# A change to a kernel

A Trainium2 kernel in raw Bass. Each change is traced through the code before it is run; then its result is given, and at the end why.

## The inputs

From the reference program:

~~~python
kernel_name = 'mk_gnn_preln_d4_gnn_r8_62d817'
~~~

The reference program's inputs, by name, type and shape:

~~~text
x: float32 [6250, 128]
src: int32 [106250]
dst: int32 [106250]
edge_type_4: int32 [106250]
edge_weight: float32 [106250]
L0_gnn_weight: float32 [128, 128]
L0_gnn_bias: float32 [128, 1]
L1_gnn_W: float32 [128, 128]
L1_gnn_att_src: float32 [4, 32]
L1_gnn_att_dst: float32 [4, 32]
L1_gnn_bias: float32 [128]
L2_gnn_WAl: float32 [4, 128, 128]
L2_gnn_WAr: float32 [4, 128, 128]
L2_gnn_bA: float32 [4, 128]
L2_gnn_WBl: float32 [4, 128, 128]
L2_gnn_WBr: float32 [4, 128, 128]
L2_gnn_bB: float32 [4, 128]
L2_gnn_Wlin: float32 [1024, 128]
L2_gnn_blin: float32 [128]
L3_gnn_W1: float32 [128, 128]
L3_gnn_b1: float32 [128]
L3_gnn_gamma1: float32 [128]
L3_gnn_beta1: float32 [128]
L3_gnn_W2: float32 [128, 128]
L3_gnn_b2: float32 [128]
L3_gnn_gamma2: float32 [128]
L3_gnn_beta2: float32 [128]
~~~

## The kernel

This version passes the check below. Parts that the changes do not touch are left out, as marked.

~~~python
import numpy as np
import concourse.bass as bass
from concourse import mybir
from contextlib import ExitStack
F32 = mybir.dt.float32
I32 = mybir.dt.int32
I16 = mybir.dt.int16
BF16 = mybir.dt.bfloat16
ALU = mybir.AluOpType
ACT = mybir.ActivationFunctionType
AX = mybir.AxisListType
P = 128
class Steps:
    def __init__(self, eng, sem):
        self.eng, self.sem, self.n = eng, sem, 0
    def __call__(self, ins):
        ins.then_inc(self.sem, 1)
        self.n = self.n + 1
        hold(self.eng, self.sem, self.n)
def hold(eng, sem, value):
    eng.wait_ge(sem, value)
def hold_here(eng, sem, value):
    eng.wait_ge(sem, value)
    eng.nop(nofuse=True)
def program(nc, x, src, dst, etype, weight, w0, b0, w1, att_src, att_dst, b1,
            wal, war, ba, wbl, wbr, bb, wlin, blin,
            g1w, g1b, g1gamma, g1beta, g2w, g2b, g2gamma, g2beta, out):
    N, D = x.shape
    E = src.shape[0]
    NT4 = wal.shape[0]
    HEADS, DH = att_src.shape
    NB = -(-N // P)
    LASTN = N - (NB - 1) * P
    GB = 7
    NG = NB // GB
    assert NG * GB == NB
    CT = 4
    RING = 4
    RP, RK = 104, 8
    NT = RP * RK
    NCH = NT // CT
    NIT = NCH // RING
    assert NT * P >= E and NCH % RING == 0
    CE = CT * P
    FULLT = E // P
    TAILE = E - FULLT * P
    LASTK = FULLT - (RK - 1) * RP
    XW = D + HEADS
    MIN_NORM = 1e-15
    MAXNORM = float(np.float32(1.0) - np.float32(0.004))
    CLIP = float(np.float32(1.0 - 1e-7))
    EPS = 1e-5
    BIG = 1e30
    FAR = 2.0 ** 50
    LIF_T = 25
    SLOTS = 4
    REGS = 4
    assert NB % SLOTS == 1
    BUCKETS = NIT
    assert NB <= BUCKETS - 2
    BATCH = 16
    EARLY = 6 * BATCH
    MIDDLE = EARLY + 21 * BATCH
    assert NT % (2 * BATCH) == 0
    NBP = NB + 1
    NP3 = 3
    def dram(name, shape, dt=F32):
        return nc.dram_tensor(name, shape, dt, kind="Internal").ap()
# ... lines 69 to 77 left out
    with ctx:
        def sb(name, shape, dt=F32):
            return ctx.enter_context(nc.sbuf_tensor(name, shape, dt))
        def sem(name):
            return ctx.enter_context(nc.semaphore(name))
        X = sb("X", [P, NB * D])
        H = sb("H", [P, NBP * D])
        T = sb("T", [P, NT * 2 * HEADS])
        ACC = sb("ACC", [P, NB * XW])
        EX = sb("EX", [P, NT * HEADS])
        IOTA = sb("IOTA", [P, NBP * P], I16)
# ... lines 89 to 91 left out
        SRCF = sb("SRCF", [P, NT])
        KEYF = sb("KEYF", [P, NT])
        DSTF = sb("DSTF", [P, NT])
        WF = sb("WF", [P, NT])
        PB = sb("PB", [P, NBP])
        IDENT = sb("IDENT", [P, P])
        LOWER = sb("LOWER", [P, P])
        RANGES = sb("RANGES", [1, REGS * NCH], I32)
        RANGES_SRC = sb("RANGES_SRC", [1, REGS * NCH], I32)
        REC = sb("REC", [P, 2 * NT])
        REC3 = REC[:, :].rearrange("p (t w) -> p t w", w=2)
        LIST_KEY, LIST_SRC = REC3[:, :, 0], REC3[:, :, 1]
        PLACE = sb("PLACE", [P, NT], I32)
        KCOL = sb("KCOL", [P, BUCKETS])
        CHUNK_AT = sb("CHUNK_AT", [P, 1])
        ONE = sb("ONE", [P, 1])
        SM = sb("SM", [P, 24 * NB])
        NODE = SM[:, 0:NB]
        DST2 = SM[:, 0:NT]
        AM = sb("AM", [P, NB * HEADS])
        AMP = sb("AMP", [P, NBP * NP3 * HEADS], BF16)
        DINV = sb("DINV", [P, NB])
        SRCI = sb("SRCI", [P, NT], I32)
        KEYI = KEYF[:, :].bitcast(I32)
        G = sb("GATHERED", [P, RING * CT * NP3 * D // 2])
        G3 = G[:, 0:RING * CT * XW].rearrange("p (t f) -> p t f", f=XW)
        GP3 = G[:, :].bitcast(BF16).rearrange("p (t f) -> p t f", f=NP3 * D)
        OH = sb("OH", [P, 2 * CT * P])
        OHB = OH[:, :].bitcast(BF16)
        EQ = sb("EQ", [P, CT * P])
        EQB = EQ[:, :].bitcast(BF16)
        SCR = sb("SCR", [P, CT * P])
        SCRB = SCR[:, :].bitcast(BF16)
        WSB = sb("WSB", [P, P], BF16)
        ROWI = sb("ROWI", [P, RING * CE], I16)
        HT = ROWI[:, 0:2 * GB * P].bitcast(F32)
        SMALL = sb("SMALL", [P, 64])
        AT_MORE = sb("AT_MORE", [P, CT * HEADS])
        W0T = sb("W0T", [P, D])
        W1X = sb("W1X", [P, D + 2 * HEADS])
        WG = sb("WG", [P, 2 * D])
        WL2 = sb("WL2", [P, (2 * NT4 + 1) * D])
        VEC = sb("VEC", [P, 9 * D])
        YROW, B1R, BXR, GB1, GG1, GE1, GB2, GG2, GE2 = (VEC[:, k * D:(k + 1) * D] for k in range(9))
        ATT = EQ[:, D:3 * D]
        ACB = ACC[:, :].bitcast(BF16)
        PS = ctx.enter_context(nc.psum_tensor("PS", [P, 8 * 512], F32))
        def bank(k, n=1):
            return PS[:, 512 * k:512 * (k + n)]
        RI = T[0:RP, 0:3 * RK * P].bitcast(I32)
        RF = H[0:RP, 0:4 * RK * P]
        RSZ = RK * P
        R16 = H[0:RP, 4 * RK * P:5 * RK * P].bitcast(I16)
        SAME, BEFORE, PLACEF, BUCKET = (EX[:, k * NT:(k + 1) * NT] for k in range(4))
        RANGEF_SRC = H[0:1, 0:4 * NCH]
        TOTALS, ALLS, STARTS, ONES = (H[:, 1024 + k * BUCKETS:1024 + (k + 1) * BUCKETS] for k in range(4))
        OFFSETS, AT_OR_BEFORE = (H[:, 1024 + k * BUCKETS:1024 + (k + 1) * BUCKETS] for k in (4, 5))
        SELF = H[:, 2048:2048 + NT]
        NB_STAGE, NB_HT = (ACC[:, 2048 + k * D:2048 + (k + 1) * D] for k in range(2))
        NB_TYPED = ACC[:, 0:NP3 * NT4 * D // 2].bitcast(BF16)
        NB_REST = ACC[:, 1024:1024 + NT4 * D]
        DR = ACC[0:RP, 0:2 * CE].bitcast(I32)
        WN = ACC[:, 2 * CE:2 * CE + 4 * NT4 * D]
        WT = ACC[:, 2 * CE + 4 * NT4 * D:2 * CE + 8 * NT4 * D]
        BROW = SCR[0:2 * NT4, 0:D]
        BCOL = SMALL[:, 0:2 * NT4]
        WLIN = T[:, 3 * RSZ:3 * RSZ + 2 * NT4 * D]
        W0N = EQ[:, 3 * D:4 * D]
        RANGEF = T[0:1, 4 * RSZ:4 * RSZ + 4 * NCH]
# ... lines 161 to 170 left out
        s_dve = sem("s_dve")
# ... lines 172 to 177 left out
        class Walk:
            def __init__(self, n, gathers=True, adds=True, rounds=0, gathered=None, like=None, joins=False):
                self.free = sem(f"free_{n}")
                self.turn = like.turn + 1 if like else 0
                self.rounds = rounds
                self.gathered = gathered or [sem(f"gathered_{n}_{u}") for u in range(RING if gathers or adds else 0)]
                if not adds:
                    return
                if joins:
                    self.joined, self.more_joined = sem(f"joined_{n}"), sem(f"more_joined_{n}")
                self.onehot = like.onehot if like else sem(f"onehot_{n}")
                self.sums = like.sums if like else sem(f"sums_{n}")
                self.added = sem(f"added_{n}")
                self.more_onehot = sem(f"more_onehot_{n}")
# ... lines 192 to 199 left out
        ROWS_BEFORE = {"g1": 0, "ga": NIT}
# ... lines 201 to 222 left out
        nb_high, nb_rest, nb_middle = sem("nb_high"), sem("nb_rest"), sem("nb_middle")
        lif = sem("lif")
        over_ready = sem("over_ready")
        spk_ready = sem("spk_ready")
        spk_counted = sem("spk_counted")
        counts_out = sem("counts_out")
        class Dense:
            def __init__(self, n, product=True):
                self.stage = sem(f"dense_stage_{n}")
                self.tr = sem(f"dense_tr_{n}")
                if product:
                    self.ht = sem(f"dense_ht_{n}")
                    self.mm = sem(f"dense_mm_{n}")
                self.out = sem(f"dense_out_{n}")
        c_term = sem("c_term")
        c_out = sem("c_out")
        typed_made = sem("typed_made")
        typed_stored = [sem(f"typed_stored_{k}") for k in range(SLOTS)]
# ... lines 241 to 248 left out
        N_LOADS = 39
# ... lines 250 to 253 left out
            def read(c, p=0, table=RANGES):
                eng.load(regs[p], table[0:1, bass.ds(c * REGS, REGS)])
                for k in range(2):
                    eng.reg_alu(counts[p][k], regs[p][k], 0, ALU.max)
            def values(p, names):
                return [eng.snap(r, min_val=0, max_val=b) for r, b in zip(counts[p] + regs[p][2:], names)]
            def block_values(p):
                return values(p, (NB, NB * NCH, NB - 1))
            def blocks(c, table=RANGES):
                read(c, 0, table)
                return block_values(0)
            def others(p):
                return eng.If_ne(counts[p][0], 0)
            return read, blocks, block_values, others
        def within(a, limit):
            return nc.s_assert_within(a, 0, limit - 1, skip_runtime_bounds_check_because="the chunk "
                                      "table's counts end at the chunk's highest node")
        def spread(a, n=D):
            k = a.shape[1]
            return a.rearrange("p (k o) -> p k o", o=1).to_broadcast([P, k, n])
        def over(a, k):
            f = a.shape[1]
            return a.rearrange("p (o f) -> p o f", o=1).to_broadcast([P, k, f])
        def typed_stage(k):
            return G[:, k * NT4 * D:(k + 1) * NT4 * D]
        def nb_part(i):
            return NB_TYPED.rearrange("p (t i f) -> p t i f", t=NT4, i=NP3)[:, :, i, :]
        def by_type(a):
            return a.rearrange("p (t f) -> p t f", t=NT4)
        JOINED = [EQ[:, k * D:(k + 1) * D] for k in range(3)]
        def small(k):
            return SM[:, k * NB:(k + 1) * NB]
        STAGE = G[:, 0:GB * D]
        def onehot(p, t=0, n=1, of=OH):
            return of[:, (p * CT + t) * P:(p * CT + t + n) * P]
        def group(a, g):
            return a[:, g * GB:(g + 1) * GB, :]
        def product(g, t, F, c0=0, c1=None):
            at = (2 + 3 * (g % 2) + t // 3) * 512 + (t % 3) * F
            return PS[:, at + c0:at + (F if c1 is None else c1)]
        def group_of(k, g):
            return small(k)[:, g * GB:(g + 1) * GB]
        VX = T[:, 0:RING * CT * XW].rearrange("p (t f) -> p t f", f=XW)
        Z = T[:, RING * CT * XW:RING * CT * XW + NT * HEADS]
        A_DST = EX[:, 0:NT * HEADS]
        RUN = RK * P
        DST16 = ACC[0:RP, 0:RUN // 2].bitcast(I16)
        DSTL = ACC[0:RP, RUN // 2:RUN // 2 + RUN]
        RESET = ACC[0:RP, 2 * RUN:3 * RUN + 1]
        FIRSTS, LASTS = (ACC[0:RP, (3 + k) * RUN + 8:(4 + k) * RUN + 8] for k in range(2))
        MAXL = [H[0:RP, h * RUN:(h + 1) * RUN] for h in range(HEADS)]
        ENDS = SMALL[0:RP, 0:4 * HEADS]
        CARRY = SMALL[0:RP, 4 * HEADS:6 * HEADS]
        ENDS_ROW = EQ[0:HEADS, 0:4 * RP]
        CARRY_ROW = SCR[0:HEADS, 0:2 * RP]
        ROW_SCRATCH = SCR[0:HEADS, 2 * RP:4 * RP]
        def z_chunk(c):
            return Z[:, bass.ds(c * CT * HEADS, CT * HEADS)].rearrange("p (t h) -> p t h", h=HEADS)
        def z_runs(h):
            return Z.rearrange("q (p k h) -> q h k p", k=RK, h=HEADS)[:, h, :, :]
        def runs_bank(h):
            return PS[:, 1024 * h:1024 * (h + 1)].rearrange("q (b f) -> q b f", b=2)[:, :, 0:4 * RP] \
                .rearrange("q b (k p) -> q b k p", p=RP)
        MEM = [ACC[:, k * GB * D:(k + 1) * GB * D] for k in range(2)]
        NEG = ACC[:, 2 * GB * D:3 * GB * D]
        OVER = [ACC[:, k * GB * D:(k + 1) * GB * D] for k in (3, 4)]
        SPK = [ACB[:, k * GB * D:(k + 1) * GB * D] for k in (10, 11)]
        IDB = WSB[:, :]
        TURNED, NODE_TERM = (PS[:, 1024 * k:1024 * k + GB * D] for k in (1, 2))
        SPIKES = PS[:, 0:1024].rearrange("p (a f) -> p a f", a=2)[:, :, 0:GB * D // 2]
        SQ_T = (H[:, 0:NB * D], T[:, 0:NB * D], ACT.Square)
        requests = {
            "before_l0": [SQ_T,
                          (small(0), small(1), ACT.Sqrt),
                          (T[:, 0:NB * D], H[:, 0:NB * D], ACT.Square),
                          (small(2), small(3), ACT.Sqrt),
                          (SMALL[:, 41:42], SMALL[:, 40:41], ACT.Sqrt),
                          (SMALL[:, 43:44], SMALL[:, 42:43], ACT.Tanh)],
            "l0": [(H[:, 0:NB * D], T[:, 0:NB * D], ACT.Square),
                   (small(4), small(5), ACT.Sqrt),
                   (small(10), small(11), ACT.Ln),
# ... lines 335 to 350 left out
        def _(sp):
            def bcast(dst_, src_):
                n = src_.shape[0]
                sp.dma_start(dst_, src_.rearrange("(o n) -> o n", o=1).to_broadcast([P, n])).then_inc(s_in, 16)
            def load(dst_, src_):
                sp.dma_start(dst_, src_).then_inc(s_in, 16)
            sp.wait_ge(s_pad, 3)
            full = (RK - 1) * RP * P
            for k, a in enumerate((src, dst, etype, weight)):
                rows = RI[:, k * RSZ:(k + 1) * RSZ] if k < 3 else RF[:, 3 * RSZ:4 * RSZ]
                load(rows[:, 0:(RK - 1) * P].rearrange("p (k e) -> p k e", e=P),
                     a[0:full].rearrange("(k p e) -> p k e", p=RP, e=P))
# ... lines 363 to 401 left out
            def store_groups(name, table, rows):
                for g in range(NG):
                    sp.wait_ge(n_out, norms[name] * NG + g + 1)
                    sp.dma_start(table[g * GB * P:(g + 1) * GB * P, :].rearrange("(b p) f -> p b f", p=P),
                                 group(rows, g)).then_inc(s_stored, 16)
# ... lines 407 to 417 left out
            def edge_row(c, u):
                hold(sp, walks["ga"].free, c + 1)
                sp.dma_start(ROWI[:, u * CE:(u + 1) * CE],
                             dst_rows[bass.ds(c * CE, CE)].rearrange("(o e) -> o e", o=1)
                             .to_broadcast([P, CE])).then_inc(row_in[u], 16)
            wk = walks["g1"]
            def keep_rows(i, last_):
                for u in range(RING):
                    c = RING * i + u
                    if not (last_ and u >= 1):
                        edge_row(c + 3, (u + 3) % RING)
                    hold(sp, wk.gathered[u], 16 * CT * (i + 1))
                    sp.dma_start(gat_rows[bass.ds(c, 1)].rearrange("o p f -> p (o f)"),
                                 G[:, u * CT * XW:(u + 1) * CT * XW]).then_inc(kept[u], 16)
# ... lines 432 to 482 left out
            def walk(name, table, width, rows, rows_at=G3):
                wk = walks[name]
                for c in range(NCH):
                    u = c % RING
                    pool.wait_ge(wk.free, c + 1)
                    for t in range(CT):
                        pool.indirect_dma_start(out=rows_at[:, u * CT + t, 0:width], out_offset=None, in_=table,
                                                in_offset=bass.IndirectOffsetOnAxis(
                                                    ap=rows[:, c * CT + t:c * CT + t + 1], axis=0),
                                                ).then_inc(wk.gathered[u], 16)
            pool.wait_ge(s_stored, 16)
            walk("l0", row_tabs[0], D, SRCI)
            def scatter(tiles):
                for t in tiles:
                    turn, k = divmod(t // BATCH, 2)
                    if t % BATCH == 0 and turn:
                        pool.wait_ge(listed[k], turn * (16 * BATCH))
                    pool.indirect_dma_start(out=list_dram,
                                            out_offset=bass.IndirectOffsetOnAxis(ap=PLACE[:, t:t + 1], axis=0),
                                            in_=REC[:, 2 * t:2 * t + 2], in_offset=None).then_inc(listed[k], 16)
# ... lines 503 to 519 left out
        def _(pe):
# ... lines 521 to 579 left out
            def sums(rows, ready, k, p, onehots_):
                pe.wait_ge(ready, k + 1)
                for t in range(CT):
                    r = rows(t)
                    last = mm(bank(p)[:, 0:r.shape[1]], onehot(p, t, 1, onehots_), r, start=(t == 0), stop=(t == CT - 1))
                return last
            def aggregate(name, rows_ready, rows, table=RANGES, parts=((NIT, None, None),), sets=1, onehots_=OH):
                wk = walks[name]
                emptied = wk.added if onehots_ is OH else wk.joined
                def chunk(i, u, beside):
                    c = RING * i + u
# ... lines 591 to 611 left out
            def gathered(name):
                return lambda i, u: hold(pe, walks[name].gathered[u], 16 * CT * (i + (walks[name].rounds * NIT + 1)))
            def gathered_row(u, t):
                return G3[:, u * CT + t, 0:D]
            def gathered_parts(u, t):
                return GP3[:, u * CT + t, :]
            dense("l0", 1, W0T[:, :])
            def bucket_starts():
                pe.wait_ge(totals_ready, 1)
                mm(bank(2)[:, 0:BUCKETS], LOWER[:, :], TOTALS, start=True, stop=True)
                mm(bank(3)[:, 0:BUCKETS], ONE[:, :].to_broadcast([P, P]), TOTALS,
                   start=True, stop=True).then_inc(offsets_ready, 1)
# ... lines 624 to 626 left out
            AW = NP3 * HEADS
            def spread_block(k, onehots_, b):
                for t in range(CT):
                    last = mm(bank(k)[:, t * AW:(t + 1) * AW], onehots_[:, t * P:(t + 1) * P],
                              AMP[:, bass.ds(b * AW, AW)], start=True, stop=True)
                return last
            def spread_chunk(c, u):
                p = u % 2
                read(c, 0)
                more, before, first = block_values(0)
                hold(pe, scored, c + 1)
                hold(pe, ot_ready, c + 2)
                spread_block(2 + p, EQB[:, p * CE:(p + 1) * CE], first).then_inc(adm_ready, 1)
                with others(0):
                    with pe.Fori(0, more) as w:
                        hold(pe, more_ot_ready, before + w + 2)
                        hold(pe, more_scored, 2 * (before + w) + 1)
                        spread_block(4, SCRB[:, 0:CE], within(first + w + 1, NB)).then_inc(more_adm_ready, 1)
# ... lines 645 to 663 left out
            for h in range(HEADS):
                pe.wait_ge(max_made, h + 1)
                for k in range(RK):
                    last = nc.tensor.transpose(runs_bank(h)[:, k // 4, k % 4, :], MAXL[h][:, k * P:(k + 1) * P],
                                               IDENT[0:RP, 0:RP])
                last.then_inc(max_turned, 1)
            aggregate("gb", lambda i, u: hold(pe, v_made, RING * i + (u + 1 + RING)),
                      lambda u, t: VX[:, u * CT + t, :])
            def typed_beside(g, t):
                k = norms["l2"]
                if t == 8:
                    pe.wait_ge(n_normed, k * NG + g + 1)
                    for b in range(GB):
                        last = nc.tensor.transpose(TURNED[:, b * P:(b + 1) * P], H3[:, g * GB + b, :], IDENT[:, :])
                    last.then_inc(dn.tr, 1)
                if t == 11:
                    pe.wait_ge(dn.ht, (k + 1) * NG + g + 1)
                    if g:
                        pe.wait_ge(c_out, g)
                    for b in range(GB):
                        last = mm(NODE_TERM[:, b * D:(b + 1) * D], HT[:, b * P:(b + 1) * P],
                                  WL2[:, NT4 * D:(NT4 + 1) * D], start=True, stop=True)
                    last.then_inc(c_term, 1)
                if 12 <= t < 12 + GB:
                    b = t - 12
                    n = g * GB + b
                    if n > 1:
                        pe.wait_ge(typed_made, n - 1)
                    last = mm(bank(6 + n % 2), HT[:, b * P:(b + 1) * P], WL2[:, 0:NT4 * D], start=True, stop=True)
                    last.then_inc(typed_mm, 1)
                    if b == GB - 1:
                        pe.sem_inc(dn.mm, 1)
            for g in range(NG):
                pe.wait_ge(counts_out, g + 1)
                for t in range(LIF_T):
                    pe.wait_ge(spk_ready, g * LIF_T + (t + 3))
                    for k in range(2):
                        last = mm(SPIKES[:, k, :], IDB, SPK[t % 2][:, k * (GB * D // 2):(k + 1) * (GB * D // 2)],
                                  start=(t == 0), stop=(t == LIF_T - 1))
                    last.then_inc(spk_counted, 1)
                    if g:
                        typed_beside(g - 1, t)
            for t in range(LIF_T):
                typed_beside(NG - 1, t)
            def typed_b(i, u):
                if u == 0:
                    hold(pe, nb_staged, i + 1)
                    hold(pe, nb_ht, i + 1)
                    nc.tensor.transpose(bank(2)[:, 0:P], NB_STAGE, IDENT[:, :]).then_inc(nb_turned, 1)
                if u == 1:
                    hold(pe, nb_ht, i + 2)
                    hold(pe, nb_rest, i + 1)
                    mm(bank(3), NB_HT, WL2[:, (NT4 + 1) * D:(2 * NT4 + 1) * D], start=True, stop=True).then_inc(nb_mm, 1)
# ... lines 717 to 723 left out
        def _(act):
            asked = [0]
            def answer(out_, in_, fn, **kw):
                asked[0] += 1
                act.wait_ge(s_ask, asked[0])
                nc.scalar.activation(out_, in_, fn, **kw).then_inc(s_act, 1)
            def dense(dn, before, count):
                def stage(g):
                    cols_ = slice(0, GB * D) if isinstance(g, int) else bass.ds(g * GB * D, GB * D)
                    nc.scalar.activation(STAGE, H[:, cols_], ACT.Copy).then_inc(dn.stage, 1)
                def transposed(g):
                    hold(act, dn.tr, g + (before * NG + 1))
                    nc.scalar.activation(HT[:, :], PS[:, 0:GB * D], ACT.Copy).then_inc(dn.ht, 1)
# ... lines 737 to 742 left out
            def norm_groups(name, out_rows=None, scaled=False, relu=False):
                k = norms[name]
                def scale_rows(g):
                    if g < NG:
                        for b in range(g * GB, (g + 1) * GB):
                            last = nc.scalar.activation(H3[:, b, :], T3[:, b, :], ACT.Copy, scale=DINV[:, b:b + 1])
                        last.then_inc(n_biased, 1)
# ... lines 750 to 752 left out
                for step in range(NG + 3):
# ... lines 754 to 763 left out
                    g = step - 2
                    if out_rows and 0 <= g < NG:
                        act.wait_ge(dn.tr, (k + 1) * NG + g + 1)
                        act.wait_ge(dn.mm, (k + 1) * NG + g)
                        nc.scalar.activation(HT[:, :], PS[:, 0:GB * D], ACT.Relu if relu else ACT.Copy).then_inc(dn.ht, 1)
                    g = step - 3
                    if out_rows and 0 <= g < NG:
                        act.wait_ge(dn.mm, (k + 1) * NG + g + 1)
                        out_rows(g).then_inc(n_out, 1)
            def attention_rows(g):
                F = D + 2 * HEADS
                for c0, c1, dest in ((0, XW, A3), (XW, F, AM[:, :].rearrange("p (b k) -> p b k", k=HEADS))):
                    at = (2 + 3 * (g % 2)) * 512
                    six = PS[:, at:at + 1024].rearrange("p (a f) -> p a f", a=2)[:, :, 0:3 * F] \
                        .rearrange("p a (b f) -> p a b f", f=F)[:, :, :, c0:c1]
                    nc.scalar.activation(dest[:, g * GB:g * GB + 6, :].rearrange("p (a b) f -> p a b f", a=2), six, ACT.Copy)
                    last = nc.scalar.activation(dest[:, g * GB + 6, :], product(g, 6, F, c0, c1), ACT.Copy)
                return last
            def scaled_rows(g):
                for t in range(GB):
                    last = nc.scalar.activation(T3[:, g * GB + t, :], product(g, t, D), ACT.Copy,
                                                scale=DINV[:, g * GB + t:g * GB + t + 1])
                return last
# ... lines 787 to 804 left out
            def onehot_rows(c, u, rows):
# ... lines 806 to 811 left out
                nc.scalar.activation(SCRB[:, CE:2 * CE], ROWI[:, u * CE:(u + 1) * CE], ACT.Abs,
                                     bias=NODE[:, bass.ds(first, 1)], scale=float(FAR)).then_inc(far_made, 1)
                hold(act, far_made, c + 1)
                hold(act, adm_ready, c + 1)
                nc.scalar.activation(EQB[:, p * CE:(p + 1) * CE], SCRB[:, CE:2 * CE], ACT.Relu,
                                     bias=ONE[:, :], scale=-1.0).then_inc(ot_ready, 1)
                with others(0):
                    hold(act, ot_ready, c + 2)
                    with act.Fori(0, more) as w:
                        hold(act, more_ot_ready, before + w + 1)
                        nc.scalar.activation(SCRB[:, CE:2 * CE], ROWI[:, u * CE:(u + 1) * CE], ACT.Abs,
                                             bias=NODE[:, bass.ds(within(first + w + 1, NB), 1)],
                                             scale=float(FAR)).then_inc(more_far_made, 1)
                        hold(act, more_far_made, before + w + 1)
                        hold(act, more_adm_ready, before + w + 1)
                        nc.scalar.activation(SCRB[:, 0:CE], SCRB[:, CE:2 * CE], ACT.Relu,
                                             bias=ONE[:, :], scale=-1.0).then_inc(more_ot_ready, 1)
                hold(act, ot_ready, c + 2)
                hold(act, more_ot_ready, before + more + 1)
                act.nop(nofuse=True).then_inc(walks["ga"].free, 1)
            def beside_scores(i, last_):
                for u in range(RING):
                    c = RING * i + u
                    if not (last_ and u >= 1):
                        onehot_rows(c + 3, (u + 3) % RING, 16 * (i + (1 if u == 0 else 2)))
            for u in range(3):
                onehot_rows(u, u, 16)
# ... lines 839 to 847 left out
            def spike(n, t):
                act.wait_ge(over_ready, n + 3)
                act.wait_ge(spk_counted, n + (1 if t else 2))
                nc.scalar.activation(SPK[t % 2], OVER[t % 2], ACT.Sign).then_inc(spk_ready, 1)
            def typed_beside(g, t):
                k = norms["l2"]
                if t == 2:
                    act.wait_ge(n_centered, k * NG + g + 1)
                    nc.scalar.activation(group(H3, g), group(T3, g), ACT.Square).then_inc(n_squared, 1)
                if t == 5:
                    act.wait_ge(n_var, k * NG + g + 1)
                    nc.scalar.activation(group_of(0, g), group_of(1, g), ACT.Sqrt).then_inc(n_std, 1)
                if t == 10:
                    act.wait_ge(dn.tr, (k + 1) * NG + g + 1)
                    act.wait_ge(dn.mm, (k + 1) * NG + g)
                    nc.scalar.activation(HT[:, :], TURNED, ACT.Copy).then_inc(dn.ht, 1)
                if 14 <= t < 14 + GB:
                    n = g * GB + t - 14
                    act.wait_ge(typed_mm, n + 1)
                    if n >= SLOTS:
                        act.wait_ge(typed_stored[n % SLOTS], 16 * (n // SLOTS))
                    nc.scalar.activation(typed_stage(n % SLOTS), bank(6 + n % 2), ACT.Copy).then_inc(typed_made, 1)
                    if t == 14 + GB - 1:
                        act.sem_inc(n_out, 1)
            for g in range(NG):
                for t in range(LIF_T):
                    n = g * LIF_T + t
                    act.wait_ge(lif, g * (4 * LIF_T + 1) + (4 + 4 * t))
                    act.wait_ge(spk_ready, n + (1 if t else 2))
                    nc.scalar.activation(OVER[t % 2], MEM[t % 2], ACT.Relu, bias=SMALL[:, 49:50]).then_inc(over_ready, 1)
                    if t:
                        spike(n - 1, t - 1)
                    if g:
                        typed_beside(g - 1, t)
                spike(g * LIF_T + (LIF_T - 1), LIF_T - 1)
            for t in range(LIF_T):
                typed_beside(NG - 1, t)
            def typed_b(i, u):
                if u == 0:
                    hold(act, nb_turned, i + 1)
                    nc.scalar.activation(NB_STAGE, H[:, bass.ds(i * D, D)], ACT.Copy).then_inc(nb_staged, 1)
                if u == 1:
# ... lines 890 to 906 left out
        def _(dve):
# ... lines 908 to 910 left out
            def ask():
                asks[0] += 1
                dve.sem_inc(s_ask, 1)
                dve.wait_ge(s_act, asks[0])
            def tt(o, a, b, op):
                step(v.tensor_tensor(o, a, b, op))
            def ts(o, a, s1, s2=None, op0=ALU.mult, op1=None):
                step(v.tensor_scalar(o, a, s1, s2, op0, op1) if op1 is not None
                     else v.tensor_scalar(o, a, s1, None, op0))
            def stt(o, a, s, b, op0, op1):
                step(v.scalar_tensor_tensor(out=o, in0=a, scalar=s, in1=b, op0=op0, op1=op1))
            def total(o, a, op=ALU.add):
                step(v.tensor_reduce(o, a, axis=AX.X, op=op))
# ... lines 924 to 943 left out
            step(v.tensor_copy(two[:, 0, :], SMALL[0:RP, 14:16]))
            tt(two[:, 1, :], SMALL[0:RP, 12:14], SMALL[0:RP, 14:16], ALU.subtract)
            dve.sem_inc(s_pair, 1)
            dve.wait_ge(s_cols, 1)
            def columns(a):
                return PS[:, 1024 * a:1024 * (a + 1)].rearrange("p (b f) -> p b f", b=2)[:, :, 0:4 * RP]
            def cols(t):
                return t[:, :].rearrange("p (b f) -> p b f", b=2)
# ... lines 952 to 973 left out
            def chunk_table(rows, table):
                first, count_, one, cum = (rows[:, m * NCH:(m + 1) * NCH] for m in range(4))
                PI = table[:, :].rearrange("p (c k) -> p k c", k=REGS)
                step(v.memset(one, 1.0))
                step(v.memset(table[:, :], 0))
                step(v.tensor_copy(PI[:, 0, :], count_))
                step(v.tensor_tensor_scan(cum, one, count_, 0.0, ALU.mult, ALU.add))
                tt(cum, cum, count_, ALU.subtract)
                step(v.tensor_copy(PI[:, 1, :], cum))
                step(v.tensor_copy(PI[:, 2, :], first))
# ... lines 984 to 986 left out
            def split(source, scratch, parts):
                step(v.tensor_copy(parts[0], source))
                tt(scratch, source, parts[0], ALU.subtract)
                step(v.tensor_copy(parts[1], scratch))
                tt(parts[2], scratch, parts[1], ALU.subtract)
            def norm_relu(gamma=None, beta=None, relu=True, source=X, result=H):
# ... lines 993 to 1003 left out
                else:
# ... lines 1005 to 1007 left out
                    if relu:
                        ts(R3, R3, 0.0, None, ALU.max)
            def norm_groups(name, source, bias=None, gamma=None, beta=None, add_to=None):
                k = norms[name]
                def center(g):
                    if bias is not None:
                        dve.wait_ge(n_biased, (k - norms["l3b"]) * NG + g + 1)
                        tt(group(source, g), group(source, g), over(bias, GB), ALU.add)
                    total(group_of(0, g), group(source, g))
                    ts(group_of(0, g), group_of(0, g), -1.0 / D)
                    tt(group(T3, g), group(source, g), spread(group_of(0, g)), ALU.add)
                    dve.sem_inc(n_centered, 1)
                def variance(g):
                    dve.wait_ge(n_squared, k * NG + g + 1)
                    total(group_of(1, g), group(H3, g))
                    ts(group_of(1, g), group_of(1, g), 1.0 / D, EPS, ALU.mult, ALU.add)
                    dve.sem_inc(n_var, 1)
                def normed(g):
                    dve.wait_ge(n_std, k * NG + g + 1)
                    step(v.reciprocal(group_of(0, g), group_of(0, g)))
                    if gamma is None:
                        stt(group(H3, g), group(T3, g), 0.0, spread(group_of(0, g)), ALU.max, ALU.mult)
                    else:
                        tt(group(T3, g), group(T3, g), spread(group_of(0, g)), ALU.mult)
                        tt(group(T3, g), group(T3, g), over(gamma, GB), ALU.mult)
                        tt(group(H3, g), group(T3, g), over(beta, GB), ALU.add)
                    if add_to is not None:
                        tt(group(add_to, g), group(add_to, g), group(H3, g), ALU.add)
                    dve.sem_inc(n_normed, 1)
# ... lines 1037 to 1069 left out
            def onehots(c, b, p, weights=None, column=DSTF, of=OH):
                if weights is None:
                    return v.tensor_tensor(onehot(p, 0, CT, of).rearrange("p (t w) -> p t w", t=CT),
                                           IOTA[:, bass.ds(b * P, P)].rearrange("p (o w) -> p o w", o=1)
                                           .to_broadcast([P, CT, P]),
                                           column[:, bass.ds(c * CT, CT)].rearrange("p (t o) -> p t o", o=1)
                                           .to_broadcast([P, CT, P]), ALU.is_equal)
                for t in range(CT):
                    last = v.tensor_scalar(onehot(p, t), IOTA[:, bass.ds(b * P, P)], DSTF[:, bass.ds(c * CT + t, 1)],
                                           weights[:, bass.ds(c * CT + t, 1)], ALU.is_equal, ALU.mult)
                return last
            def all_added(wk, banks, table):
                dve.wait_ge(wk.added, NCH + banks)
                more, before, first = blocks(NCH - 1, table)
                hold(dve, wk.more_added, before + more + 1)
            def aggregate(name, result, F, weights=None, ahead=None, column=DSTF, table=RANGES,
# ... lines 1086 to 1088 left out
                def add(b, p):
                    dest = result(b)
                    return v.tensor_tensor(dest, dest, bank(p)[:, 0:F], ALU.add)
                def join(p, k):
                    return v.tensor_reduce(JOINED[k], bank(p)[:, 0:NP3 * F].rearrange("p (i f) -> p f i", i=NP3),
                                           axis=AX.X, op=ALU.add)
                def add_joined(b, k):
                    dest = result(b)
                    return v.tensor_tensor(dest, dest, JOINED[k], ALU.add)
                def chunks(i, last_, beside=None):
                    ahead_values = None
                    for u in range(RING):
# ... lines 1101 to 1114 left out
                        hold(dve, wk.added, c + 2)
                        (add_joined(first, p) if joins else add(first, p)).then_inc(wk.added, 1)
                        with others(u % sets):
                            with dve.Fori(0, more) as w:
# ... lines 1119 to 1121 left out
                                if joins:
                                    hold(dve, wk.more_added, before + w + 1)
                                    join(p, 2).then_inc(wk.more_joined, 1)
                                    hold(dve, wk.more_joined, before + w + 1)
                                (add_joined(b, 2) if joins else add(b, p)).then_inc(wk.more_added, 1)
                        dve.nop(nofuse=True).then_inc(wk.free, 1)
                        if beside:
# ... lines 1129 to 1183 left out
            def project(scale, norm, tmp):
                ts(norm, norm, MIN_NORM, None, ALU.max)
                step(v.reciprocal(tmp, norm))
                ts(tmp, tmp, MAXNORM, 1.0, ALU.mult, ALU.min)
                tt(scale, scale, tmp, ALU.mult)
                ts(norm, norm, MAXNORM, None, ALU.min)
# ... lines 1190 to 1230 left out
            def bucket(j, u):
                return 2 * j + u // 2
            def same_bucket(k):
                return v.tensor_scalar(SAME, BUCKET, KCOL[:, bass.ds(k, 1)], None, ALU.is_equal)
            def count(j, u):
                if u % 2 == 0:
                    k = bucket(j, u)
                    hold(dve, counted, 2 * k + 1)
                    same_bucket(k).then_inc(counted, 1)
                    hold(dve, counted, 2 * k + 2)
                    v.tensor_reduce(TOTALS[:, bass.ds(k, 1)], SAME, axis=AX.X, op=ALU.add).then_inc(counted, 1)
# ... lines 1242 to 1268 left out
            def rank(j, u):
                if u % 2 == 0:
                    k = bucket(j, u)
                    hold(dve, ranked, 4 * k + 1)
                    same_bucket(k).then_inc(ranked, 1)
                    hold(dve, ranked, 4 * k + 2)
                    v.tensor_tensor_scan(BEFORE, ONE[:, :].to_broadcast([P, NT]), SAME, OFFSETS[:, bass.ds(k, 1)],
                                         ALU.mult, ALU.add).then_inc(ranked, 1)
                    hold(dve, ranked, 4 * k + 3)
                    v.tensor_tensor(BEFORE, BEFORE, SAME, ALU.mult).then_inc(ranked, 1)
                    hold(dve, ranked, 4 * k + 4)
                    v.tensor_tensor(PLACEF, PLACEF, BEFORE, ALU.add).then_inc(ranked, 1)
            def places():
                dve.wait_ge(ranked, 4 * (BUCKETS - 2) + 1)
                step(v.tensor_copy(SAME.bitcast(I32), PLACEF))
                step(v.tensor_single_scalar(BEFORE.bitcast(I32), SAME.bitcast(I32), 7, ALU.logical_shift_right))
                step(v.tensor_copy(BUCKET, BEFORE.bitcast(I32)))
                stt(PLACEF, BUCKET, -float(P), PLACEF, ALU.mult, ALU.add)
                stt(PLACEF, PLACEF, float(NT), BUCKET, ALU.mult, ALU.add)
                step(v.tensor_copy(PLACE[:, :], PLACEF))
                dve.sem_inc(placed, 1)
                dve.wait_ge(s_range_src, 48)
                chunk_table(RANGEF_SRC, RANGES_SRC)
# ... lines 1292 to 1329 left out
            AMPV = AMP[:, :].rearrange("p (b i k) -> p i b k", i=NP3, k=HEADS)
# ... lines 1331 to 1351 left out
            def at_edges(o, k):
                return v.tensor_reduce(o, bank(k)[:, 0:n * NP3].rearrange("p (t i k) -> p t k i", t=CT, i=NP3),
                                       axis=AX.X, op=ALU.add)
# ... lines 1355 to 1394 left out
            LAST_MAX, FIRST_MAX, FIRST_DST, LAST_DST = (ENDS_ROW[:, k * RP:(k + 1) * RP] for k in range(4))
            OTHER, MANY = (ROW_SCRATCH[:, k * RP:(k + 1) * RP] for k in range(2))
            FROM_LEFT, FROM_RIGHT = (CARRY_ROW[:, k * RP:(k + 1) * RP] for k in range(2))
# ... lines 1398 to 1413 left out
            for h in range(HEADS):
                stt(MAXL[h], FIRSTS, CARRY[:, h:h + 1], MAXL[h], ALU.add, ALU.max)
                stt(MAXL[h], LASTS, CARRY[:, HEADS + h:HEADS + h + 1], MAXL[h], ALU.add, ALU.max)
                dve.sem_inc(max_made, 1)
            step(v.memset(ACC[:, :], 0.0))
            for h in range(HEADS):
                dve.wait_ge(max_turned, h + 1)
                for b in range(2):
                    tt(z_runs(h)[:, 4 * b:4 * b + 4, :], z_runs(h)[:, 4 * b:4 * b + 4, :], runs_bank(h)[:, b, :, :], ALU.subtract)
                dve.sem_inc(z_ready, 1)
            dve.sem_inc(v_made, RING)
            wk = walks["gb"]
            def weigh(c, u, rows):
                hold(dve, wk.gathered[u], rows)
                hold(dve, ex_kept, c + 1)
                v.tensor_tensor(VX[:, u * CT:(u + 1) * CT, 0:D].rearrange("p t (h d) -> p t h d", h=HEADS),
                                G3[:, u * CT:(u + 1) * CT, 0:D].rearrange("p t (h d) -> p t h d", h=HEADS),
                                VX[:, u * CT:(u + 1) * CT, D:XW].rearrange("p t (h o) -> p t h o", o=1)
                                .to_broadcast([P, CT, HEADS, DH]), ALU.mult).then_inc(v_made, 1)
            def ahead(i, c, u, last_):
                if not (last_ and u == RING - 1):
                    weigh(c + 1, (u + 1) % RING, 16 * (i + (1 if u < RING - 1 else 2)))
            dve.sem_inc(wk.free, RING)
            weigh(0, 0, 16)
            aggregate("gb", lambda b: ACC[:, bass.ds(b * XW, XW)], XW, None, ahead)
            DEN = SM[:, 0:NB * HEADS].rearrange("p (b h) -> p b h", h=HEADS)
            ts(DEN, A3[:, :, D:XW], 1e-16, None, ALU.add)
            step(v.reciprocal(DEN, DEN))
            tt(T3.rearrange("p b (h d) -> p b h d", h=HEADS),
               A3[:, :, 0:D].rearrange("p b (h d) -> p b h d", h=HEADS),
               SM[:, 0:NB * HEADS].rearrange("p (b h o) -> p b h o", h=HEADS, o=1)
               .to_broadcast([P, NB, HEADS, DH]), ALU.mult)
            tt(T3, T3, over(B1R, NB), ALU.add)
            step(v.tensor_copy(IDB, IDENT[:, :]))
            dve.sem_inc(lif, 1)
            dve.sem_inc(over_ready, 2)
            dve.sem_inc(spk_ready, 2)
            dve.sem_inc(spk_counted, 2)
            dve.sem_inc(counts_out, 1)
            HALF = GB * D // 2
            def half(a, h):
                return a[:, h * HALF:(h + 1) * HALF]
            def typed_beside(g, t):
                k = norms["l2"]
                if t == 0:
                    tt(group(X3, g), group(X3, g), group(T3, g), ALU.add)
                    total(group_of(0, g), group(X3, g))
                    ts(group_of(0, g), group_of(0, g), -1.0 / D)
                    tt(group(T3, g), group(X3, g), spread(group_of(0, g)), ALU.add)
                    dve.sem_inc(n_centered, 1)
                if t == 4:
                    dve.wait_ge(n_squared, k * NG + g + 1)
                    total(group_of(1, g), group(H3, g))
                    ts(group_of(1, g), group_of(1, g), 1.0 / D, EPS, ALU.mult, ALU.add)
                    dve.sem_inc(n_var, 1)
                if t == 7:
                    dve.wait_ge(n_std, k * NG + g + 1)
                    step(v.reciprocal(group_of(0, g), group_of(0, g)))
                    stt(group(H3, g), group(T3, g), 0.0, spread(group_of(0, g)), ALU.max, ALU.mult)
                    dve.sem_inc(n_normed, 1)
                if t == 14:
                    dve.wait_ge(c_term, g + 1)
                    tt(group(T3, g), NODE_TERM.rearrange("p (b f) -> p b f", f=D), over(BXR, GB), ALU.add)
                    dve.sem_inc(c_out, 1)
                    tt(group(X3, g), group(X3, g), group(T3, g), ALU.add)
            for g in range(NG):
                cur = T[:, g * GB * D:(g + 1) * GB * D]
                at = g * (4 * LIF_T + 1) + 1
                dve.wait_ge(lif, at)
                v.memset(NEG, 0.0).then_inc(lif, 1)
                for t in range(LIF_T):
                    n = g * LIF_T + t
                    dve.wait_ge(over_ready, n + (1 if t else 2))
                    for h in range(2):
                        dve.wait_ge(lif, at + (1 + 4 * t) - (1 if t and h == 0 else 0))
                        v.scalar_tensor_tensor(out=half(MEM[t % 2], h), in0=half(NEG, h), scalar=-0.9,
                                               in1=half(cur, h), op0=ALU.mult, op1=ALU.add).then_inc(lif, 1)
                    for h in range(2):
                        dve.wait_ge(lif, at + (2 + 4 * t + h))
                        v.scalar_tensor_tensor(out=half(NEG, h), in0=half(MEM[t % 2], h), scalar=1.0,
                                               in1=half(MEM[t % 2], h), op0=ALU.is_gt,
                                               op1=ALU.subtract).then_inc(lif, 1)
                    if g:
                        typed_beside(g - 1, t)
                dve.wait_ge(spk_counted, (g + 1) * LIF_T + 2)
                v.tensor_scalar(cur.rearrange("p (a f) -> p a f", a=2), SPIKES, 1.0 / LIF_T, None,
                                ALU.mult).then_inc(counts_out, 1)
            dve.wait_ge(counts_out, NG + 1)
            for t in range(LIF_T):
                typed_beside(NG - 1, t)
            step(v.tensor_copy(KEYI, KEYF[:, :]))
            dve.sem_inc(walks["l2"].free, RING)
            other = ACC[:, 2560:2560 + NT]
            tt(other, SRCF[:, :], DSTF[:, :], ALU.is_equal)
            stt(other, DSTF[:, :], 1.0, other, ALU.add, ALU.mult)
            tt(DST2, DSTF[:, :], other, ALU.subtract)
            for s in (nb_turned, nb_ht, nb_mm, nb_made, nb_high, nb_rest, nb_middle):
                dve.sem_inc(s, 1)
            dve.sem_inc(nb_stored, 16)
            def typed_b(i, u):
                if u == 2:
                    hold(dve, nb_high, i + 2)
                    hold(dve, nb_made, i + 1)
                    v.tensor_tensor(by_type(NB_REST), by_type(bank(3)), nb_part(0), ALU.subtract).then_inc(nb_rest, 1)
                if u == 3:
                    hold(dve, nb_middle, i + 2)
                    hold(dve, nb_rest, i + 2)
                    v.tensor_tensor(nb_part(2), by_type(NB_REST), nb_part(1), ALU.subtract).then_inc(nb_made, 1)
            aggregate("l2", lambda b: X[:, bass.ds(b * D, D)], D, column=DST2[:, :],
                      parts=((NB, typed_b, None), (NIT - 1 - NB, None, None)))
# ... lines 1524 to 1527 left out
            def gcn(name):
                dve.sem_inc(walks[name].free, RING)
                dve.wait_ge(s_stored, 16 * ((stores[name] + 1) * NG + 1))
                aggregate(name, lambda b: T[:, bass.ds(b * D, D)], D, WF)
                dve.sem_inc(walked, 1)
# ... lines 1533 to 1537 left out
_INS = ["x", "src", "dst", "edge_type_4", "edge_weight", "L0_gnn_weight", "L0_gnn_bias", "L1_gnn_W",
# ... lines 1539 to 1541 left out
def kernel(**inputs):
# ... lines 1543 to 1546 left out
    for name in _INS:
        a = np.ascontiguousarray(inputs[name])
        arrays[f"in_{name}"] = a
        args.append(nc.dram_tensor(f"in_{name}", a.shape, mybir.dt.from_np(a.dtype), kind="ExternalInput").ap())
    out = nc.dram_tensor("out_x", inputs["x"].shape, F32, kind="ExternalOutput").ap()
# ... lines 1552 to 1555 left out
~~~

## The check

Each version is built for the chip and then run in the instruction-level simulator with its race detector on. The run must end, and the outputs must be finite and agree with the reference within bounds. A version can fail by a data race, a semaphore race, a deadlock, NaN or inf, wrong values, a read of memory that it has not written, or a refusal by the build. The simulator fills memory that was never written with NaN and refuses most reads of bytes that still belong to an earlier tile.

## Change 1, to the kernel above

~~~diff
--- before.py
+++ after.py
@@ -281,6 +281,8 @@
         def by_type(a):
             return a.rearrange("p (t f) -> p t f", t=NT4)
         JOINED = [EQ[:, k * D:(k + 1) * D] for k in range(3)]
+        def lif_done(g, t):
+            return g * (4 * LIF_T - 4) + 1 + (4 * t - 2 if t else 0)
         def small(k):
             return SM[:, k * NB:(k + 1) * NB]
         STAGE = G[:, 0:GB * D]
@@ -315,11 +317,12 @@
             return PS[:, 1024 * h:1024 * (h + 1)].rearrange("q (b f) -> q b f", b=2)[:, :, 0:4 * RP] \
                 .rearrange("q b (k p) -> q b k p", p=RP)
         MEM = [ACC[:, k * GB * D:(k + 1) * GB * D] for k in range(2)]
-        NEG = ACC[:, 2 * GB * D:3 * GB * D]
+        HALF = GB * D // 2
+        NEG = [PS[:, 2048 + 512 * h:2048 + 512 * h + HALF] for h in range(2)]
         OVER = [ACC[:, k * GB * D:(k + 1) * GB * D] for k in (3, 4)]
         SPK = [ACB[:, k * GB * D:(k + 1) * GB * D] for k in (10, 11)]
         IDB = WSB[:, :]
-        TURNED, NODE_TERM = (PS[:, 1024 * k:1024 * k + GB * D] for k in (1, 2))
+        TURNED = NODE_TERM = PS[:, 1024:1024 + GB * D]
         SPIKES = PS[:, 0:1024].rearrange("p (a f) -> p a f", a=2)[:, :, 0:GB * D // 2]
         SQ_T = (H[:, 0:NB * D], T[:, 0:NB * D], ACT.Square)
         requests = {
@@ -673,13 +676,13 @@
                 k = norms["l2"]
                 if t == 8:
                     pe.wait_ge(n_normed, k * NG + g + 1)
+                    if g:
+                        pe.wait_ge(c_out, g)
                     for b in range(GB):
                         last = nc.tensor.transpose(TURNED[:, b * P:(b + 1) * P], H3[:, g * GB + b, :], IDENT[:, :])
                     last.then_inc(dn.tr, 1)
                 if t == 11:
                     pe.wait_ge(dn.ht, (k + 1) * NG + g + 1)
-                    if g:
-                        pe.wait_ge(c_out, g)
                     for b in range(GB):
                         last = mm(NODE_TERM[:, b * D:(b + 1) * D], HT[:, b * P:(b + 1) * P],
                                   WL2[:, NT4 * D:(NT4 + 1) * D], start=True, stop=True)
@@ -872,9 +875,9 @@
             for g in range(NG):
                 for t in range(LIF_T):
                     n = g * LIF_T + t
-                    act.wait_ge(lif, g * (4 * LIF_T + 1) + (4 + 4 * t))
+                    act.wait_ge(lif, lif_done(g, t) + 2 if t else 1)
                     act.wait_ge(spk_ready, n + (1 if t else 2))
-                    nc.scalar.activation(OVER[t % 2], MEM[t % 2], ACT.Relu, bias=SMALL[:, 49:50]).then_inc(over_ready, 1)
+                    nc.scalar.activation(OVER[t % 2], MEM[t % 2] if t else T[:, g * GB * D:(g + 1) * GB * D], ACT.Relu, bias=SMALL[:, 49:50]).then_inc(over_ready, 1)
                     if t:
                         spike(n - 1, t - 1)
                     if g:
@@ -1450,7 +1453,6 @@
             dve.sem_inc(spk_ready, 2)
             dve.sem_inc(spk_counted, 2)
             dve.sem_inc(counts_out, 1)
-            HALF = GB * D // 2
             def half(a, h):
                 return a[:, h * HALF:(h + 1) * HALF]
             def typed_beside(g, t):
@@ -1478,21 +1480,26 @@
                     tt(group(X3, g), group(X3, g), group(T3, g), ALU.add)
             for g in range(NG):
                 cur = T[:, g * GB * D:(g + 1) * GB * D]
-                at = g * (4 * LIF_T + 1) + 1
-                dve.wait_ge(lif, at)
-                v.memset(NEG, 0.0).then_inc(lif, 1)
+                dve.wait_ge(lif, lif_done(g, 0))
+                if g:
+                    dve.wait_ge(counts_out, g + 1)
                 for t in range(LIF_T):
                     n = g * LIF_T + t
-                    dve.wait_ge(over_ready, n + (1 if t else 2))
-                    for h in range(2):
-                        dve.wait_ge(lif, at + (1 + 4 * t) - (1 if t and h == 0 else 0))
-                        v.scalar_tensor_tensor(out=half(MEM[t % 2], h), in0=half(NEG, h), scalar=-0.9,
-                                               in1=half(cur, h), op0=ALU.mult, op1=ALU.add).then_inc(lif, 1)
-                    for h in range(2):
-                        dve.wait_ge(lif, at + (2 + 4 * t + h))
-                        v.scalar_tensor_tensor(out=half(NEG, h), in0=half(MEM[t % 2], h), scalar=1.0,
-                                               in1=half(MEM[t % 2], h), op0=ALU.is_gt,
-                                               op1=ALU.subtract).then_inc(lif, 1)
+                    at = lif_done(g, t)
+                    mem = MEM[t % 2] if t else cur
+                    if t:
+                        dve.wait_ge(over_ready, n + 1)
+                        for h in range(2):
+                            dve.wait_ge(lif, at - (1 - h))
+                            v.scalar_tensor_tensor(out=half(mem, h), in0=NEG[h], scalar=-0.9,
+                                                   in1=half(cur, h), op0=ALU.mult, op1=ALU.add).then_inc(lif, 1)
+                    if t < LIF_T - 1:
+                        for h in range(2):
+                            if t:
+                                dve.wait_ge(lif, at + (1 + h))
+                            v.scalar_tensor_tensor(out=NEG[h], in0=half(mem, h), scalar=1.0,
+                                                   in1=half(mem, h), op0=ALU.is_gt,
+                                                   op1=ALU.subtract).then_inc(lif, 1)
                     if g:
                         typed_beside(g - 1, t)
                 dve.wait_ge(spk_counted, (g + 1) * LIF_T + 2)
~~~

### Trace

1. The hunks in order:
   - `lif_done(g, t)` is a new count on semaphore `lif`.
   - `NEG` moves from SBUF `ACC` to two PSUM slices at columns 2048 and 2560. `HALF` moves up. `NODE_TERM` moves from column 2048 to share column 1024 with `TURNED`.
   - PE `typed_beside`: the `c_out` wait moves from t == 11 to t == 8.
   - ACT: the `lif` wait is recounted, and step t = 0 reads `T` instead of `MEM[0]`.
   - DVE: the local `HALF` goes.
   - DVE LIF loop: the memset goes, a `counts_out` wait is added, step 0 uses `cur` as membrane, and the last step skips `NEG`.

2. PSUM geometry. `bank(k)` is 512 fp32 columns. The printed W1X, WSB and transposes fit D = 128, so GB*D = 896 and HALF = 448. `NEG[0]` is 2048..2495 in bank 4 and `NEG[1]` is 2560..3007 in bank 5; neither crosses a bank. `SPIKES` holds banks 0 and 1, `TURNED`/`NODE_TERM` banks 2 and 3 (1024..1919), `bank(6 + n % 2)` banks 6 and 7. With `NODE_TERM` gone from banks 4 and 5, no PE or ACT line of the LIF phase names them. The Trainium skill's PSUM page makes two engines on one bank and quadrant an error, so this separation matters; DVE is alone there.

3. Operand legality. `out=NEG[h]` is an fp32 PSUM write by VectorE with both inputs in SBUF. `in0=NEG[h]`, `in1=half(cur, h)` has one PSUM tensor input. The PSUM page allows 4-byte writes and at most one PSUM tensor input. All start at partition 0. Legal.

4. Do earlier users of banks 4 and 5 finish first? The preceding "gb" aggregate's PE results are added by DVE itself, and DVE then runs the `DEN` and `T3` steps before the loop. The tail of `aggregate` is left out, but `ts(DEN, A3...)` needs every addition finished. Afterwards the "l2" aggregate's matmuls wait for one-hots that DVE makes only after its last `NEG` access. Closed by program dependence.

5. Count of `lif`. It starts at 1. Per group: t = 0 adds 2 (only `NEG`), t = 1..23 add 4 each = 92, t = 24 adds 2 (only `MEM`). Total 96 = 4*25 - 4. `lif_done(0,1)` = 3, `lif_done(0,2)` = 7, `lif_done(0,24)` = 95, `lif_done(1,0)` = 97. All agree.

6. DVE self-ordering. At t = 1, h = 0 waits 2 (`NEG[0]` of t = 0 complete), h = 1 waits 3 (`NEG[1]`). `NEG` then waits 4 and 5, i.e. the two `MEM` halves. At t = 12, at = 47: waits 46 and 47 for the two `NEG` halves of t = 11, then 48 and 49. At t = 24, waits 94 and 95; the `NEG` pair is skipped and nothing reads it later.
   At t = 0 the `NEG` writes have no inner wait. Could they overtake the reads of the last step of the preceding group? `dve.wait_ge(lif, lif_done(g, 0))` is 97 for g = 1, which includes both those reads. Closed there. The input `cur` was completed by `tt(T3, T3, over(B1R, NB), ...)` under `step`.

7. Is step 0 the same arithmetic? Before: -0.9*0 + cur = cur. Now mem = cur, and `NEG` = (cur > 1) - cur is written before the first read at t = 1, all 448 columns of each half. So no unwritten PSUM is read, and values match.

8. ACT waits. `lif_done(g, t) + 2 if t else 1` parses as (lif_done + 2) if t, else 1. For t = 1, g = 0 it is 5: both `MEM` halves. For t = 24 it is 97, the last increment of the group, hence reachable. For t = 0 it reads `T` group g at lif >= 1.
   Could group g of `T` be changed before or during that read? `typed_beside(g - 1, t)` changes only groups below g, and the counts write into `cur` of g waits `spk_counted >= (g + 1) * LIF_T + 2`, which needs the spike of t = 0 and therefore that activation complete. Closed. `OVER` and `SPK` lie in `ACC`; their first writes follow `lif` = 1, after DVE finished reading `A3`.

9. Is a `MEM` buffer overwritten before ACT has read it? `over_ready` starts at 2, so `n + 1` means the activation of n - 2 is done. At t = 1, `MEM[1]` was last read at (g-1, 23), which is n - 3. At t = 2, `MEM[0]` was last read at (g-1, 24), n - 3. At t = 3, `MEM[1]` was read at n - 2. All are covered although t = 0 no longer waits, since t = 0 writes no `MEM`.
   `OVER[0]` at t = 0 is guarded by `spk_ready >= n + 2`, the spike of n - 1, which covers the last step of g - 1.

10. The added `counts_out` wait: it starts at 1, and group g-1's counts bring it to g + 1. DVE itself issued that increment, so no cycle; it orders the counts in `T` before `typed_beside(g-1, 0)` reads them.

11. Shared banks 2 and 3. PE writes `TURNED` at t = 8; ACT copies it at t = 10 after `dn.tr` and raises `dn.ht`; PE waits `dn.ht` before the `NODE_TERM` products at t = 11; DVE reads at t = 14 after `c_term` and raises `c_out` after the completed `tt`. The next group's transposes wait `c_out >= g` at t = 8. Every handover is covered, and each product is a single start/stop one, so cleared bits harm nothing.

12. Does the moved wait close a cycle? For g = 1, PE at t = 8 needs `c_out` 1, raised by DVE at t = 14 one group earlier, or the tail loop for the last group with group NG-2 already done. DVE at its t = 14 needs PE t = 11, which needs spike 11, issued by ACT at t = 12, whose `MEM` 12 DVE has already made. ACT t = 10 needs PE t = 8, which needs spike 8, issued at ACT t = 9. No cycle.

13. Names: `HALF` and `lif_done` are visible by closure; `half` is used only on `mem` and `cur`. Left-out lines could name `NEG`, but no printed line does otherwise.

14. No fault survives. The riskiest new access is PE's `TURNED` transposes over the banks DVE reads as `NODE_TERM`; `pe.wait_ge(c_out, g)` at t == 8 closes it. The forecast is a pass.

Verdict before the run: it passes the check (chance of passing: 92 in 100).

### Result

The version passed the check. It also gave the right result on a Trainium2 chip.

## Why change 1 passed

A near version failed with a data race:

~~~text
RaceCondition: Single-core race (core 0)
READ(T) without proper synchronization with prior op WRITE(T) which is DVE instruction #2519, but this READ is only synchronized with DVE instructions through #2518.
Prior Instruction I-27878 : DVE TensorScalarPtr wait:S[spk_counted]>=27 out=[dt.float32@T_set:[[6656, 128], [1, 896]]] in=[dt.float32@PS_set:[[4096, 128], [512, 2], [1, 448]], 0.04] op0=AluOpType.mult reverse0=False op1=AluOpType.bypass reverse1=False apply_transpose=False is_tensor_scalar_addr=False is_scalar_tensor_tensor=False is_tensor_tensor_scan=False negate_second_output=False  update:S[counts_out]++1
[cut]
~~~

From that version to this one:

~~~diff
--- before.py
+++ after.py
@@ -1482,4 +1482,6 @@
                 cur = T[:, g * GB * D:(g + 1) * GB * D]
                 dve.wait_ge(lif, lif_done(g, 0))
+                if g:
+                    dve.wait_ge(counts_out, g + 1)
                 for t in range(LIF_T):
                     n = g * LIF_T + t
~~~

The easiest break is at the group boundary on VectorE. Group g-1 ends with `v.tensor_scalar(cur..., SPIKES, ...)`, which writes the counts into its slice of `T`. At t = 0 of group g, `typed_beside(g - 1, 0)` reads that slice in `tt(group(X3, g), group(X3, g), group(T3, g), ALU.add)`.

Before the change, `v.memset(NEG, 0.0)` and the t = 0 updates came in between. Their `lif` waits, up to `at + 3`, covered increments of instructions issued after the counts write, so that write was ordered too. Change 1 removes the memset and leaves the t = 0 `NEG` writes without inner waits. The remaining `lif_done(g, 0)` wait counts only increments issued before the counts write.

The added `dve.wait_ge(counts_out, g + 1)` waits for the write itself: `counts_out` starts at 1 and each group adds one.

The near version lacks only that wait. Its message names the write to columns 0 to 895 of `T` with `S[spk_counted]>=27`, which is group 0, and says that the read is ordered only through #2518, one short of #2519. The read's own line is cut; it is likely the `tt` above. The deciding rule comes from the message and from the Trainium skill's VectorE page: same-engine order does not make a read after a write safe. The near version on a chip: not run.

The trace in hindsight. Step 10 decided it: group g-1's counts bring `counts_out` to g + 1, and the wait orders that write before `typed_beside(g-1, 0)` reads `T`. Recounted, a group adds 2 + 92 + 2 = 96 to `lif`, so `lif_done(1, 0)` is 97, as step 5 says. Step 2 inferred D = 128; the message's 896 and 448 agree with it. Step 4 rested partly on the left-out tail of `aggregate`, and step 13 on left-out lines that could name `NEG`; the passes leave no failure there in the runs made. Step 14 ranked the shared `TURNED` banks as riskiest, while the near run shows the fault that step 10's wait closes.

To carry over. When a first-iteration instruction and its waits are removed from a loop, check which earlier write on the same engine those waits also ordered, and find the wait that now covers its next read.
